# Transformer block: linear attention across heads, GELU and ReLU feed-forward layers

A Trainium2 kernel in raw Bass, and a series of changes to it. Each change is traced through the code, then its result is given.

The kernel sends 32 tiles of 256 tokens through a software pipeline: `run` gives each of the five engines a body that is unrolled for `i` 0 to 4, looped for 5 to 31 and unrolled for 32 to 35, and the stages work on tiles `i` to `i - 4`. SP moves data between HBM and SBUF and re-lays Q, K, V and the attention sums inside SBUF. TensorE transposes through PSUM bank `turn` and multiplies into `wide`, `rows` and `score`, with float32 operands split into high and low float32r parts, and into `summed`, with plain float32 operands. ScalarE, VectorE and GpSimd do activations, splits, masks, normalisation and residual sums. All order between engines comes from counting semaphores that only rise: `after` turns `(sem, tile, k, per)` into a wait for `tile * per + k`, a Python integer in unrolled bodies, where a negative tile gives no wait and a tile past 31 waits for the final count, and a snapped register in the loop.

## The inputs

The reference program's inputs, by name, type and shape:

~~~text
L0_attn_x: float32 [8, 1024, 256]
L0_attn_ln1_w: float32 [256]
L0_attn_ln1_b: float32 [256]
L0_attn_q_w: float32 [256, 256]
L0_attn_q_b: float32 [256]
L0_attn_k_w: float32 [256, 256]
L0_attn_k_b: float32 [256]
L0_attn_v_w: float32 [256, 256]
L0_attn_v_b: float32 [256]
L0_attn_o_w: float32 [256, 256]
L0_attn_o_b: float32 [256]
L0_attn_ln2_w: float32 [256]
L0_attn_ln2_b: float32 [256]
L0_attn_fc_w: float32 [1024, 256]
L0_attn_fc_b: float32 [1024]
L0_attn_proj_w: float32 [256, 1024]
L0_attn_proj_b: float32 [256]
L0_ffn_W1: float32 [256, 1024]
L0_ffn_b1: float32 [1024]
L0_ffn_W2: float32 [1024, 256]
L0_ffn_b2: float32 [256]
~~~

## The kernel

This version passes the check below.

~~~python
from contextlib import ExitStack
import concourse.bass as bass
from concourse import mybir
F32 = mybir.dt.float32
F32R = mybir.dt.float32r
ALU = mybir.AluOpType
ACT = mybir.ActivationFunctionType
P = 128
T = 8192
C = 256
KC = C // P
F = 1024
FB = F // P
H, D = 16, 16
TT = 256
TA = TT // P
NT = T // TT
CH = P // H
NCH = P // CH
EPS = 1e-5
DEPTH = 4
def after(eng, *needs, own=False):
    values = []
    for sem, tile, k, per in needs:
        if isinstance(tile, int):
            if tile >= 0:
                values.append((sem, min(tile, NT - 1) * per + (k if tile < NT else per)))
        else:
            values.append((sem, eng.snap(tile * per + k)))
    for sem, value in values:
        eng.wait_ge(sem, value)
        if own and not isinstance(value, int):
            eng.nop(nofuse=True)
def live(tile):
    return not isinstance(tile, int) or 0 <= tile < NT
def run(eng, body):
    for i in range(DEPTH + 1):
        body(i, True)
    with eng.Fori(DEPTH + 1, NT) as i:
        body(i, False)
    for i in range(NT, NT + DEPTH):
        body(i, True)
def build(nc, x, wqkv, bqkv, ln1w, ln1b, wo, bo, ln2w, ln2b, wfc, bfc, wproj, bproj, w1, b1, w2, b2, ident_in, mask_in, out):
    with ExitStack() as ctx:
        def sb(name, shape, dt=F32):
            return ctx.enter_context(nc.sbuf_tensor(name, shape, dt))
        def sem(name):
            return ctx.enter_context(nc.semaphore(name))
        WQKV = [sb(f"wqkv_{p}", [P, KC, 3 * C], F32R) for p in "hl"]
        WO = [sb(f"wo_{p}", [P, KC, C], F32R) for p in "hl"]
        WFC = [sb(f"wfc_{p}", [P, KC, F], F32R) for p in "hl"]
        WPROJ = [sb(f"wproj_{p}", [P, FB, C], F32R) for p in "hl"]
        W1 = [sb(f"w1_{p}", [P, KC, F], F32R) for p in "hl"]
        W2 = [sb(f"w2_{p}", [P, FB, C], F32R) for p in "hl"]
        ident = sb("ident", [P, P])
        mask = sb("mask", [P, P])
        bqkv_raw = sb("bqkv_raw", [P, 6])
        bfc_raw = sb("bfc_raw", [P, FB])
        qkv_bias = sb("qkv_bias", [P, 6])
        fc_bias = sb("fc_bias", [P, FB])
        b1_sb = sb("b1_sb", [P, FB])
        ln1 = sb("ln1", [P, 2, KC])
        ln2 = sb("ln2", [P, 2, KC])
        bo_rows = sb("bo_rows", [P, C])
        bproj_rows = sb("bproj_rows", [P, C])
        b2_rows = sb("b2_rows", [P, C])
        minus_half = sb("minus_half", [P, TA])
        X = sb("X", [P, TA, C])
        XC = sb("XC", [P, TA, C])
        Y = sb("Y", [P, TA, C])
        X2 = sb("X2", [P, TA, C])
        RES = sb("RES", [P, TA, C])
        X3 = sb("X3", [P, TA, C])
        Z3 = sb("Z3", [P, TA, C])
        X3B = sb("X3B", [P, TA, C])
        OUTB = sb("OUTB", [P, TA, C])
        ZT = [sb(f"zt_{p}", [P, KC, TT], F32R) for p in "hl"]
        Z2T = [sb(f"z2t_{p}", [P, KC, TT], F32R) for p in "hl"]
        Z3T = [sb(f"z3t_{p}", [P, KC, TT], F32R) for p in "hl"]
        HB = [sb(f"hidden_{p}", [P, FB, TT], F32R) for p in "hl"]
        HF = sb("hidden_f32", [P, 2, 2 * TT])
        EXPRELU = sb("exp_relu", [P, 4, TA * KC * P])
        QKH = [sb(f"{n}_hi", [P, TA, KC * P], F32R) for n in "qk"]
        QKL = [sb(f"{n}_lo", [P, TA, KC * P], F32R) for n in "qk"]
        VN = sb("VN", [P, TA, KC * P])
        QD = sb("QD", [P, H * P], F32R)
        KD = sb("KD", [P, H * P], F32R)
        VD = sb("VD", [P, H * P])
        VC = sb("VC", [P, TA * NCH, 2 * D])
        A = sb("A", [P, 4, 4 * P])
        ND = sb("ND", [P, H, 8, 8])
        NN = sb("NN", [P, 4, 2, 64])
        DD = sb("DD", [P, 4, 2, 64])
        AT = sb("AT", [P, TA, KC, P])
        ATH = sb("AT_hi", [P, TA, KC, P], F32R)
        ATL = sb("AT_lo", [P, TA, KC, P], F32R)
        bn = {n: sb(f"bn_{n}", [P, TA, 6]) for n in ("x", "xc", "x2", "x3")}
        mv = {n: sb(f"mv_{n}", [P, TA, 2]) for n in ("x", "xc", "x2", "x3")}
        ve = {n: sb(f"ve_{n}", [P, TA]) for n in ("x", "xc", "x2", "x3")}
        rs = {n: sb(f"rs_{n}", [P, TA]) for n in ("x", "xc", "x2", "x3")}
        sq = sb("sq", [P, TA])
        sv = sb("sv", [P, TA])
        se = sb("se", [P, TA])
        rz1 = sb("rz1", [P, TA])
        rz = sb("rz", [P, TA])
        def bank(name):
            return ctx.enter_context(nc.psum_tensor(name, [P, 512], F32))
        turn = bank("turn")
        wide = [bank("wide_a"), bank("wide_b")]
        rows = bank("rows")
        score = [bank("score_0"), bank("score_1")]
        summed = [bank("summed_0"), bank("summed_1")]
        const_loaded = sem("const_loaded")
        w_loaded = [sem(f"w_loaded_{n}") for n in range(6)]
        w_scaled, w_hi, w_lo, w_bias_sum, w_bias = (sem(n) for n in ("w_scaled", "w_hi", "w_lo", "w_bias_sum", "w_bias"))
        ones_set = sem("ones_set")
        x_loaded = sem("x_loaded")
        xc_loaded = sem("xc_loaded")
        bn_done = {n: sem(f"bn_done_{n}") for n in bn}
        stats = {n: sem(f"stats_{n}") for n in bn}
        scale = {n: sem(f"scale_{n}") for n in bn}
        z_ready, z2_ready, z3_ready = sem("z_ready"), sem("z2_ready"), sem("z3_ready")
        z_turned, z2_turned, z3_turned = sem("z_turned"), sem("z2_turned"), sem("z3_turned")
        zh, z2h, z3h = sem("zh"), sem("z2h"), sem("z3h")
        zl, z2l, z3l = sem("zl"), sem("z2l"), sem("z3l")
        qkv_ready = sem("qkv_ready")
        qk_act = sem("qk_act")
        v_act = sem("v_act")
        qk_made = sem("qk_made")
        qk_hi = sem("qk_hi")
        qk_lo = sem("qk_lo")
        q_moved, k_moved = sem("q_moved"), sem("k_moved")
        v_moved = sem("v_moved")
        v_turned = sem("v_turned")
        vc_ready = sem("vc_ready")
        scored = sem("scored")
        masked = sem("masked")
        a_used = sem("a_used")
        nd_ready = sem("nd_ready")
        num_moved, den_moved = sem("num_moved"), sem("den_moved")
        den_inverted = sem("den_inverted")
        at_made = sem("at_made")
        at_hi, at_lo = sem("at_hi"), sem("at_lo")
        y_ready, yb_ready = sem("y_ready"), sem("yb_ready")
        xc_biased = sem("xc_biased")
        o_ready, x2_ready, res_ready = sem("o_ready"), sem("x2_ready"), sem("res_ready")
        fc_ready, gelu_made, h_hi, h_lo = sem("fc_ready"), sem("gelu_made"), sem("h_hi"), sem("h_lo")
        proj_ready, x3_ready, x3b_ready = sem("proj_ready"), sem("x3_ready"), sem("x3b_ready")
        w1_ready, relu_made, g_hi, g_lo = sem("w1_ready"), sem("relu_made"), sem("g_hi"), sem("g_lo")
        w2_ready, out_ready = sem("w2_ready"), sem("out_ready")
        stored = sem("stored")
        x_rows = x.rearrange("(n p a) c -> n p (a c)", p=P, a=TA)
        x_rows_c = x.rearrange("(n s jj i a) c -> n jj s i (a c)", s=8, jj=2, i=8, a=TA)
        out_rows_c = out.rearrange("(n s jj i a) c -> n jj s i (a c)", s=8, jj=2, i=8, a=TA)
        stage_v = VD[:, :]
        stage_a = A[:, :, :].rearrange("p b n -> p (b n)")
        stage_e = EXPRELU[:, :, :].rearrange("p b n -> p (b n)")
        WEIGHTS = [
            (wqkv, stage_v, KC, 3 * C, WQKV, ln1), (wfc, stage_a, KC, F, WFC, ln2),
            (wproj, stage_e, FB, C, WPROJ, None), (w1, stage_v, KC, F, W1, None),
            (w2, stage_a, FB, C, W2, None), (wo, stage_e, KC, C, WO, None),
        ]
        def staged(n):
            _, stage, blocks, width, _, _ = WEIGHTS[n]
            return stage[:, 0:blocks * width].rearrange("p (k n) -> p k n", k=blocks)
        block = ctx.enter_context(nc.Block())
        @block.sync
        def _(sp):
            consts = [(ident[:], ident_in), (mask[:], mask_in), (ln1[:, 0, :], ln1w), (ln1[:, 1, :], ln1b),
                      (ln2[:, 0, :], ln2w), (ln2[:, 1, :], ln2b), (bqkv_raw[:], bqkv), (bfc_raw[:], bfc), (b1_sb[:], b1),
                      (bo_rows[:], bo.partition_broadcast(P)), (bproj_rows[:], bproj.partition_broadcast(P)),
                      (b2_rows[:], b2.partition_broadcast(P))]
            for n, (source, _, _, _, _, _) in enumerate(WEIGHTS):
                if n == 1:
                    for dst, src in consts:
                        sp.dma_start(dst, src).then_inc(const_loaded, 16)
                if n >= 3:
                    sp.wait_ge(w_lo, n - 2)
                if n == 3:
                    sp.wait_ge(w_bias_sum, 1)
                if n == 4:
                    sp.wait_ge(w_bias_sum, 2)
                sp.dma_start(staged(n), source.rearrange("(k p) n -> p k n", p=P)).then_inc(w_loaded[n], 16)
            sp.wait_ge(const_loaded, 16 * len(consts))
            def body(i, peeled):
                a, q, c, f = i, i - 1, i - 2, i - 4
                if live(c):
                    after(sp, (res_ready, c - 1, 1, 1), own=True)
                    for jj in range(2):
                        sp.dma_start(XC[64 * jj:64 * jj + 64, :, :].rearrange("p a c -> p (a c)"),
                                     x_rows_c[c, jj]).then_inc(xc_loaded, 16)
                    after(sp, (nd_ready, c, 2, 2), (at_made, c - 1, 2, 2), own=True)
                    for j in range(4):
                        for dst, part, moved in ((DD, D, den_moved), (NN, 0, num_moved)):
                            sp.dma_start(dst[:, j, :, :].rearrange("p m t -> p (m t)"),
                                         ND[32 * j + part:32 * j + part + D, :, :, :].rearrange("p h s i -> p (h s i)"))\
                              .then_inc(moved, 16)
                if live(a):
                    after(sp, (z_turned, a - 1, 1, 1), own=True)
                    sp.dma_start(X[:, :, :].rearrange("p a c -> p (a c)"), x_rows[a]).then_inc(x_loaded, 16)
                if live(q):
                    after(sp, (v_act, q, 1, 1), (v_turned, q - 1, 1, 1), own=True)
                    for g in range(TA):
                        sp.dma_start(VD[D * g:D * g + D, :], VN[:, g, :]).then_inc(v_moved, 16)
                    after(sp, (scored, q - 1, 8, 8), own=True)
                    for t, (dst, his, moved) in enumerate(((QD, (0, 2), q_moved), (KD, (0, 1), k_moved))):
                        after(sp, (qk_hi, q, t + 1, 2), own=True)
                        for g in range(TA):
                            for h in his:
                                sp.dma_start(dst[64 * g + D * h:64 * g + D * h + D, :].bitcast(F32),
                                             QKH[t][:, g, :].bitcast(F32)).then_inc(moved, 16)
                    for t, (dst, lo, moved) in enumerate(((QD, 1, q_moved), (KD, 2, k_moved))):
                        after(sp, (qk_lo, q, t + 1, 2), own=True)
                        for g in range(TA):
                            sp.dma_start(dst[64 * g + D * lo:64 * g + D * lo + D, :].bitcast(F32),
                                         QKL[t][:, g, :].bitcast(F32)).then_inc(moved, 16)
                if live(f):
                    after(sp, (out_ready, f, 1, 1), own=True)
                    for jj in range(2):
                        sp.dma_start(out_rows_c[f, jj],
                                     OUTB[64 * jj:64 * jj + 64, :, :].rearrange("p a c -> p (a c)")).then_inc(stored, 16)
            run(sp, body)
            sp.wait_ge(stored, 32 * NT)
        @block.tensor
        def _(pe):
            pe.wait_ge(const_loaded, 16 * 12)
            for n, (b, ln, blocks) in enumerate(((wide[0], ln1, 6), (wide[1], ln2, FB))):
                pe.wait_ge(w_loaded[n], 16)
                for m in range(blocks):
                    for k in range(KC):
                        mm = pe.matmul(b[:, m:m + 1], staged(n)[:, k, P * m:P * m + P], ln[:, 1, k:k + 1],
                                       start=(k == 0), stop=(k == KC - 1))
                mm.then_inc(w_bias_sum, 1)
            pe.wait_ge(w_lo, 6)
            pe.wait_ge(w_bias, 2)
            def product(dst, hi_lo_w, hi_lo_x, parts, last_sem=None):
                passes = [(0, 0), (1, 0), (0, 1)]
                n = len(parts)
                for k, (w, xx) in enumerate(parts):
                    for m, (pw, px) in enumerate(passes):
                        mm = pe.matmul(dst, w(hi_lo_w[pw]), xx(hi_lo_x[px]), start=(k == 0 and m == 0),
                                       stop=(k == n - 1 and m == 2))
                return mm
            def turn_rows(z):
                for g in range(TA):
                    for k in range(KC):
                        mm = pe.transpose(turn[:, TT * k + P * g:TT * k + P * g + P], z[:, g, P * k:P * k + P], ident[:])
                return mm
            def blocks_of(w, zt, first, dst):
                for b in range(2):
                    lo = P * (first + b)
                    mm = product(dst[:, TT * b:TT * b + TT], w, zt,
                                 [(lambda v, k=k: v[:, k, lo:lo + P], lambda v, k=k: v[:, k, :]) for k in range(KC)])
                return mm
            def token_rows(act, w, count, wait_block=None):
                for g in range(TA):
                    dst = rows[:, C * g:C * g + C]
                    for k in range(count):
                        if wait_block and g == 0:
                            wait_block(k)
                        for m, (pa, pw) in enumerate([(0, 0), (1, 0), (0, 1)]):
                            mm = pe.matmul(dst, act(pa, k, g), w[pw][:, k, :], start=(k == 0 and m == 0),
                                           stop=(k == count - 1 and m == 2))
                return mm
            def chunks(n):
                g, k = n % 2, n // 2
                for c, i in enumerate((2 * k, 2 * k + 1, 8 + 2 * k, 8 + 2 * k + 1)):
                    yield g, c, i, 2 * g + i // 8, i % 4
            def body(i, peeled):
                q, b, m, f = i - 1, i - 2, i - 3, i - 4
                def scores(n):
                    if n == 0:
                        after(pe, (q_moved, b, 96, 96), (k_moved, b, 96, 96), (masked, b - 1, 7, 8))
                    elif n == 1:
                        after(pe, (masked, b - 1, 8, 8))
                    else:
                        after(pe, (masked, b, n - 1, 8))
                    for g, c, ch, _, _ in chunks(n):
                        mm = pe.matmul(score[g][:, P * c:P * c + P], KD[64 * g:64 * g + 3 * D, ch:H * P:NCH],
                                       QD[64 * g:64 * g + 3 * D, ch:H * P:NCH], start=True, stop=True)
                    mm.then_inc(scored, 1)
                def weighted(n):
                    if n == 0:
                        after(pe, (vc_ready, b, 1, 1), (masked, b, 1, 8), (nd_ready, b - 1, 1, 2))
                    elif n == 4:
                        after(pe, (masked, b, 5, 8), (nd_ready, b - 1, 2, 2))
                    else:
                        after(pe, (masked, b, n + 1, 8))
                    for g, c, ch, j, place in chunks(n):
                        mm = pe.matmul(summed[n // 4][32 * j:32 * j + 32, P * place:P * place + P], VC[:, NCH * g + ch, :],
                                       A[:, n % 4, P * c:P * c + P], start=True, stop=True)
                    mm.then_inc(a_used, 1)
                def turn_z2():
                    extra = [(z3l, f - 1, 1, 1)] if peeled else []
                    after(pe, (z2_ready, m, 1, 1), (vc_ready, b, 1, 1), *extra)
                    turn_rows(X2).then_inc(z2_turned, 1)
                if live(b):
                    scores(0)
                    scores(1)
                    for n in range(8):
                        weighted(n)
                        if n + 2 < 8:
                            scores(n + 2)
                        if n == 3 and live(m):
                            turn_z2()
                elif live(m):
                    turn_z2()
                if live(q):
                    extra = [(vc_ready, q - 1, 1, 1)] if peeled else []
                    after(pe, (z_ready, q, 1, 1), (z2l, m, 1, 1), *extra)
                    turn_rows(X).then_inc(z_turned, 1)
                if live(m):
                    for n in range(4):
                        if n == 0:
                            extra = [(v_act, q - 1, 1, 1), (gelu_made, m - 1, 4, 4)] if peeled else []
                            after(pe, (z2l, m, 1, 1), (relu_made, f - 1, 4, 4), *extra)
                        elif n >= 2:
                            after(pe, (gelu_made, m, n - 1, 4))
                        blocks_of(WFC, Z2T, 2 * n, wide[n % 2]).then_inc(fc_ready, 1)
                if live(f):
                    extra = [(z2l, m, 1, 1), (z3l, f - 1, 1, 1)] if peeled else []
                    after(pe, (z3_ready, f, 1, 1), (zl, q, 1, 1), *extra)
                    turn_rows(Z3).then_inc(z3_turned, 1)
                if live(q):
                    for t in range(3):
                        if t == 0:
                            extra = [(v_act, q - 1, 1, 1)] if peeled else []
                            after(pe, (zl, q, 1, 1), (gelu_made, m, 3, 4), *extra)
                        elif t == 1:
                            after(pe, (gelu_made, m, 4, 4))
                        else:
                            after(pe, (qk_act, q, 1, 2))
                        blocks_of(WQKV, ZT, 2 * t, wide[t % 2]).then_inc(qkv_ready, 1)
                if live(m):
                    extra = [(x2_ready, b - 1, 1, 1)] if peeled else []
                    after(pe, (out_ready, f - 1, 1, 1), *extra)
                    def h_block(k):
                        if k % 2 == 0:
                            after(pe, (h_lo, m, k // 2 + 1, 4))
                    token_rows(lambda part, k, g: HB[part][:, k, P * g:P * g + P], WPROJ, FB, h_block).then_inc(proj_ready, 1)
                if live(f):
                    for n in range(4):
                        if n == 0:
                            extra = [(gelu_made, m, 4, 4), (relu_made, f - 1, 4, 4)] if peeled else []
                            after(pe, (z3l, f, 1, 1), (qk_act, q, 2, 2), *extra)
                        elif n == 1:
                            after(pe, (v_act, q, 1, 1))
                        else:
                            after(pe, (relu_made, f, n - 1, 4))
                        blocks_of(W1, Z3T, 2 * n, wide[(n + 1) % 2]).then_inc(w1_ready, 1)
                if live(b):
                    after(pe, (at_hi, b, 1, 1), (at_lo, b, 1, 1), (x3_ready, m, 1, 1))
                    token_rows(lambda part, k, g: (ATH, ATL)[part][:, g, k, :], WO, KC).then_inc(o_ready, 1)
                if live(q):
                    extra = [(zl, q, 1, 1)] if peeled else []
                    after(pe, (v_moved, q, 32, 32), (z3l, f, 1, 1), *extra, own=True)
                    for ch in range(NCH):
                        mm = pe.transpose(turn[:, TA * D * ch:TA * D * ch + TA * D], VD[0:TA * D, ch:H * P:NCH],
                                          ident[0:TA * D, 0:TA * D])
                    mm.then_inc(v_turned, 1)
                if live(f):
                    extra = [(x3_ready, m, 1, 1), (out_ready, f - 1, 1, 1)] if peeled else []
                    after(pe, (x2_ready, b, 1, 1), *extra)
                    def g_block(k):
                        if k % 2 == 0:
                            after(pe, (g_lo, f, k // 2 + 1, 4))
                    token_rows(lambda part, k, g: HB[part][:, k, P * g:P * g + P], W2, FB, g_block).then_inc(w2_ready, 1)
            run(pe, body)
        @block.scalar
        def _(act):
            for n, (_, _, _, _, w, ln) in enumerate(WEIGHTS):
                act.wait_ge(w_loaded[n], 16)
                if ln is not None:
                    act.wait_ge(w_scaled, n + 1)
                act.activation(w[0][:], staged(n), ACT.Copy).then_inc(w_hi, 1)
            act.wait_ge(w_bias, 2)
            act.wait_ge(const_loaded, 16 * 12)
            def body(i, peeled):
                q, b, m, f = i - 1, i - 2, i - 3, i - 4
                def sums(u):
                    after(act, (a_used, b, 4 * u + 4, 8), *([(num_moved, b - 1, 64, 64), (den_moved, b - 1, 64, 64)] if u == 0 else []))
                    act.activation(ND[:, :, :, 4 * u:4 * u + 4].rearrange("p h s i -> p i h s"),
                                   summed[u][:, :].rearrange("p (i h s) -> p i h s", i=4, h=H), ACT.Copy).then_inc(nd_ready, 1)
                def hi_part(dst, turned, tile, readers, signal):
                    after(act, (turned, tile, 1, 1), *readers)
                    act.activation(dst[:, :, :].rearrange("p k t -> p (k t)"), turn[:, :], ACT.Copy).then_inc(signal, 1)
                if live(b):
                    sums(0)
                if live(m):
                    hi_part(Z2T[0], z2_turned, m, [(fc_ready, m - 1, 4, 4)], z2h)
                if live(b):
                    sums(1)
                if live(q):
                    hi_part(ZT[0], z_turned, q, [(qkv_ready, q - 1, 3, 3)], zh)
                if live(m):
                    for n in range(4):
                        extra = [(h_lo, m - 1, 4, 4)] if peeled and n < 2 else []
                        free = (g_lo, f - 1, 4, 4) if n < 2 else (h_lo, m, n - 1, 4)
                        after(act, (fc_ready, m, n + 1, 4), free, *extra)
                        for k in range(2):
                            ins = act.activation(HF[:, n % 2, TT * k:TT * k + TT], wide[n % 2][:, TT * k:TT * k + TT], ACT.Gelu,
                                                 bias=fc_bias[:, 2 * n + k:2 * n + k + 1])
                        ins.then_inc(gelu_made, 1)
                if live(f):
                    hi_part(Z3T[0], z3_turned, f, [(w1_ready, f - 1, 4, 4)], z3h)
                if live(q):
                    for t in range(2):
                        after(act, (qkv_ready, q, t + 1, 3), (qk_lo, q - 1, t + 1, 2))
                        for s, fn in ((0, ACT.Exp), (2, ACT.Relu)):
                            for k in range(KC):
                                ins = act.activation(
                                    EXPRELU[:, t + s, :].rearrange("p (g m t) -> p g m t", g=TA, m=KC)[:, :, k, :],
                                    wide[t % 2][:, TT * k:TT * k + TT].rearrange("p (g t) -> p g t", g=TA), fn,
                                    bias=qkv_bias[:, 2 * t + k:2 * t + k + 1])
                        ins.then_inc(qk_act, 1)
                    after(act, (qkv_ready, q, 3, 3), (v_moved, q - 1, 32, 32))
                    for k in range(KC):
                        ins = act.activation(VN[:, :, :].rearrange("p g (m t) -> p g m t", m=KC)[:, :, k, :],
                                             wide[0][:, TT * k:TT * k + TT].rearrange("p (g t) -> p g t", g=TA), ACT.Identity,
                                             bias=qkv_bias[:, 4 + k:5 + k])
                    ins.then_inc(v_act, 1)
                    for t, moved in enumerate((q_moved, k_moved)):
                        after(act, (qk_made, q, t + 1, 2), (moved, q - 1, 96, 96))
                        act.activation(QKH[t][:, :, :].rearrange("p g n -> p (g n)"), EXPRELU[:, t, :], ACT.Copy).then_inc(qk_hi, 1)
                if live(b):
                    after(act, (at_made, b, 2, 2), (o_ready, b - 1, 1, 1))
                    act.activation(ATH[:, :, :, :].rearrange("p g m t -> p (g m t)"),
                                   AT[:, :, :, :].rearrange("p g m t -> p (g m t)"), ACT.Copy).then_inc(at_hi, 1)
                if live(f):
                    for n in range(4):
                        extra = [(g_lo, f - 1, 4, 4)] if peeled and n < 2 else []
                        free = (h_lo, m, n + 3, 4) if n < 2 else (g_lo, f, n - 1, 4)
                        after(act, (w1_ready, f, n + 1, 4), free, *extra)
                        for k in range(2):
                            ins = act.activation(HF[:, n % 2, TT * k:TT * k + TT], wide[(n + 1) % 2][:, TT * k:TT * k + TT], ACT.Relu,
                                                 bias=b1_sb[:, 2 * n + k:2 * n + k + 1])
                        ins.then_inc(relu_made, 1)
                if live(q):
                    after(act, (v_turned, q, 1, 1), (a_used, q - 1, 8, 8))
                    act.activation(VC[:, :, 0:D].rearrange("p (g c) e -> p c g e", g=TA),
                                   turn[:, :].rearrange("p (c g e) -> p c g e", g=TA, e=D), ACT.Copy).then_inc(vc_ready, 1)
            run(act, body)
        @block.gpsimd
        def _(pool):
            pool.memset(minus_half[:], -0.5).then_inc(ones_set, 1)
            pool.memset(VC[:, :, D:2 * D], 1.0).then_inc(ones_set, 1)
            pool.wait_ge(const_loaded, 16 * 12)
            pool.wait_ge(ones_set, 2)
            def body(i, peeled):
                a, b, m, f = i, i - 2, i - 3, i - 4
                def inverse_root(n, tile, per):
                    after(pool, (stats[n], tile, 1, 1), own=True)
                    pool.tensor_scalar(ve[n][:], mv[n][:, :, 1], EPS, None, ALU.add).then_inc(scale[n], 1)
                    after(pool, (scale[n], tile, 1, per), own=True)
                    pool.tensor_tensor(rs[n][:], ve[n][:], minus_half[:], ALU.pow).then_inc(scale[n], 1)
                def hidden_hi(tile, n, made, readers, signal):
                    after(pool, (made, tile, n + 1, 4), *readers, own=True)
                    pool.tensor_copy(HB[0][:, 2 * n:2 * n + 2, :].rearrange("p k t -> p (k t)"), HF[:, n % 2, :]).then_inc(signal, 1)
                if live(m):
                    for n in range(4):
                        extra = [(proj_ready, m - 1, 1, 1)] if peeled else []
                        hidden_hi(m, n, gelu_made, [(w2_ready, f - 1, 1, 1), *extra] if n == 0 else [], h_hi)
                if live(b):
                    inverse_root("xc", b, 2)
                    after(pool, (y_ready, b, 1, 1), own=True)
                    for g in range(TA):
                        ins = pool.tensor_tensor(Y[:, g, :], Y[:, g, :], bo_rows[:], ALU.add)
                    ins.then_inc(yb_ready, 1)
                    for g in range(TA):
                        ins = pool.tensor_tensor(XC[:, g, :], XC[:, g, :], bproj_rows[:], ALU.add)
                    ins.then_inc(xc_biased, 1)
                if live(m):
                    inverse_root("x3", m, 2)
                if live(a):
                    inverse_root("x", a, 7)
                    after(pool, (scale["x"], a, 2, 7), own=True)
                    pool.tensor_tensor(sq[:], rs["x"][:], rs["x"][:], ALU.mult).then_inc(scale["x"], 1)
                    after(pool, (scale["x"], a, 3, 7), own=True)
                    pool.tensor_tensor(sv[:], sq[:], mv["x"][:, :, 1], ALU.mult).then_inc(scale["x"], 1)
                    after(pool, (scale["x"], a, 4, 7), own=True)
                    pool.tensor_scalar(se[:], sv[:], EPS, None, ALU.add).then_inc(scale["x"], 1)
                    after(pool, (scale["x"], a, 5, 7), own=True)
                    pool.tensor_tensor(rz1[:], se[:], minus_half[:], ALU.pow).then_inc(scale["x"], 1)
                    after(pool, (scale["x"], a, 6, 7), own=True)
                    pool.tensor_tensor(rz[:], rz1[:], rs["x"][:], ALU.mult).then_inc(scale["x"], 1)
                if live(f):
                    for n in range(4):
                        extra = [(w2_ready, f - 1, 1, 1)] if peeled else []
                        hidden_hi(f, n, relu_made, [(proj_ready, m, 1, 1), *extra] if n == 0 else [], g_hi)
                if live(b):
                    inverse_root("x2", b, 2)
                    after(pool, (x2_ready, b, 1, 1), (xc_biased, b, 1, 1), (x3_ready, m, 1, 1), own=True)
                    pool.tensor_tensor(RES[:].rearrange("p a c -> p (a c)"), X2[:].rearrange("p a c -> p (a c)"),
                                       XC[:].rearrange("p a c -> p (a c)"), ALU.add).then_inc(res_ready, 1)
                if live(m):
                    after(pool, (x3_ready, m, 1, 1), (out_ready, f, 1, 1), own=True)
                    for g in range(TA):
                        ins = pool.tensor_tensor(X3B[:, g, :], X3[:, g, :], b2_rows[:], ALU.add)
                    ins.then_inc(x3b_ready, 1)
            run(pool, body)
        @block.vector
        def _(dve):
            dve.wait_ge(const_loaded, 16 * 12)
            for n, (_, _, blocks, width, w, ln) in enumerate(WEIGHTS):
                dve.wait_ge(w_loaded[n], 16)
                if ln is not None:
                    dve.wait_ge(w_bias_sum, n + 1)
                    for k in range(KC):
                        ins = dve.tensor_scalar(staged(n)[:, k, :], staged(n)[:, k, :], ln[:, 0, k:k + 1], None, ALU.mult)
                    ins.then_inc(w_scaled, 1)
                    raw, dst, cols = ((bqkv_raw, qkv_bias, 6), (bfc_raw, fc_bias, FB))[n]
                    dve.tensor_tensor(dst[:], wide[n][:, 0:cols], raw[:], ALU.add).then_inc(w_bias, 1)
                    dve.wait_ge(w_scaled, n + 1)
                dve.wait_ge(w_hi, n + 1)
                dve.tensor_tensor(w[1][:], staged(n), w[0][:].bitcast(F32), ALU.subtract).then_inc(w_lo, 1)
            mask4 = bass.AP(mask[:].tensor, 0, [[P, P], [0, 4], [1, P]])
            def body(i, peeled):
                a, q, b, m, f = i, i - 1, i - 2, i - 3, i - 4
                def masks(n):
                    used = (a_used, b, n - 3, 8) if n >= 4 else (a_used, b - 1, n + 5, 8)
                    after(dve, (scored, b, n + 1, 8), used)
                    dve.tensor_tensor(A[:, n % 4, :].rearrange("p (c r) -> p c r", c=4),
                                      score[n % 2][:, :].rearrange("p (c r) -> p c r", c=4), mask4, ALU.mult).then_inc(masked, 1)
                def lo_part(dst, hi, hi_sem, tile, readers, signal):
                    after(dve, (hi_sem, tile, 1, 1), *readers)
                    dve.tensor_tensor(dst[:, :, :].rearrange("p k t -> p (k t)"), turn[:, :],
                                      hi[:, :, :].rearrange("p k t -> p (k t)").bitcast(F32), ALU.subtract).then_inc(signal, 1)
                def hidden_lo(tile, n, hi_sem, signal):
                    after(dve, (hi_sem, tile, n + 1, 4))
                    dve.tensor_tensor(HB[1][:, 2 * n:2 * n + 2, :].rearrange("p k t -> p (k t)"), HF[:, n % 2, :],
                                      HB[0][:, 2 * n:2 * n + 2, :].rearrange("p k t -> p (k t)").bitcast(F32),
                                      ALU.subtract).then_inc(signal, 1)
                def statistics(n, src, tile, source_sem, per):
                    after(dve, (source_sem, tile, per, per), own=True)
                    for g in range(TA):
                        ins = dve.bn_stats(bn[n][:, g, :], src[:, g, :])
                    ins.then_inc(bn_done[n], 1)
                    after(dve, (bn_done[n], tile, 1, 1), own=True)
                    for g in range(TA):
                        ins = dve.bn_aggr(mv[n][:, g, :], bn[n][:, g, :])
                    ins.then_inc(stats[n], 1)
                def normalise(dst, src, n, r, signal):
                    for g in range(TA):
                        ins = dve.tensor_scalar(dst[:, g, :], src[:, g, :], mv[n][:, g, 0:1], r[:, g:g + 1],
                                                ALU.subtract, ALU.mult)
                    ins.then_inc(signal, 1)
                if live(b):
                    for n in range(6):
                        masks(n)
                if live(m):
                    lo_part(Z2T[1], Z2T[0], z2h, m, [(fc_ready, m - 1, 4, 4)], z2l)
                if live(b):
                    masks(6)
                    masks(7)
                if live(q):
                    lo_part(ZT[1], ZT[0], zh, q, [(qkv_ready, q - 1, 3, 3)], zl)
                if live(m):
                    for n in range(4):
                        hidden_lo(m, n, h_hi, h_lo)
                if live(f):
                    lo_part(Z3T[1], Z3T[0], z3h, f, [(w1_ready, f - 1, 4, 4)], z3l)
                if live(b):
                    statistics("xc", XC, b, xc_loaded, 32)
                if live(q):
                    for t in range(2):
                        after(dve, (qk_act, q, t + 1, 2))
                        dve.scalar_tensor_tensor(EXPRELU[:, t, :], EXPRELU[:, t, :], 1.0, EXPRELU[:, 2 + t, :],
                                                 ALU.min, ALU.add).then_inc(qk_made, 1)
                    for t, moved in enumerate((q_moved, k_moved)):
                        after(dve, (qk_hi, q, t + 1, 2), (moved, q - 1, 96, 96))
                        dve.tensor_tensor(QKL[t][:, :, :].rearrange("p g n -> p (g n)"), EXPRELU[:, t, :],
                                          QKH[t][:, :, :].rearrange("p g n -> p (g n)").bitcast(F32),
                                          ALU.subtract).then_inc(qk_lo, 1)
                if live(b):
                    after(dve, (scale["xc"], b, 2, 2), (x2_ready, b - 1, 1, 1))
                    normalise(Y, XC, "xc", rs["xc"], y_ready)
                    after(dve, (den_moved, b, 64, 64))
                    dve.reciprocal(DD[:].rearrange("p j m t -> p (j m t)"), DD[:].rearrange("p j m t -> p (j m t)"))\
                       .then_inc(den_inverted, 1)
                    after(dve, (num_moved, b, 64, 64), (den_inverted, b, 1, 1), (at_hi, b - 1, 1, 1), (at_lo, b - 1, 1, 1))
                    for g in range(TA):
                        dve.tensor_tensor(AT[:, g, :, :].rearrange("p m (j t) -> p j m t", j=2), NN[:, 2 * g:2 * g + 2, :, :],
                                          DD[:, 2 * g:2 * g + 2, :, :], ALU.mult).then_inc(at_made, 1)
                    after(dve, (at_hi, b, 1, 1), (o_ready, b - 1, 1, 1))
                    dve.tensor_tensor(ATL[:].rearrange("p g m t -> p (g m t)"), AT[:].rearrange("p g m t -> p (g m t)"),
                                      ATH[:].rearrange("p g m t -> p (g m t)").bitcast(F32), ALU.subtract).then_inc(at_lo, 1)
                if live(m):
                    after(dve, (proj_ready, m, 1, 1), (res_ready, m, 1, 1), (x3b_ready, m - 1, 1, 1), (z3_ready, m - 1, 1, 1))
                    dve.tensor_tensor(X3[:].rearrange("p a c -> p (a c)"), rows[:, :], RES[:].rearrange("p a c -> p (a c)"),
                                      ALU.add).then_inc(x3_ready, 1)
                    statistics("x3", X3, m, x3_ready, 1)
                if live(a):
                    statistics("x", X, a, x_loaded, 16)
                if live(m):
                    after(dve, (scale["x3"], m, 2, 2), (z3_turned, m - 1, 1, 1))
                    normalise(Z3, X3, "x3", rs["x3"], z3_ready)
                if live(a):
                    after(dve, (scale["x"], a, 7, 7))
                    normalise(X, X, "x", rz, z_ready)
                if live(f):
                    for n in range(4):
                        hidden_lo(f, n, g_hi, g_lo)
                if live(b):
                    after(dve, (o_ready, b, 1, 1), (yb_ready, b, 1, 1), (z2_turned, b - 1, 1, 1))
                    dve.tensor_tensor(X2[:].rearrange("p a c -> p (a c)"), rows[:, :], Y[:].rearrange("p a c -> p (a c)"),
                                      ALU.add).then_inc(x2_ready, 1)
                    statistics("x2", X2, b, x2_ready, 1)
                if live(f):
                    after(dve, (w2_ready, f, 1, 1), (x3b_ready, f, 1, 1), (stored, f - 1, 32, 32))
                    dve.tensor_tensor(OUTB[:].rearrange("p a c -> p (a c)"), rows[:, :], X3B[:].rearrange("p a c -> p (a c)"),
                                      ALU.add).then_inc(out_ready, 1)
                if live(b):
                    after(dve, (scale["x2"], b, 2, 2), (res_ready, b, 1, 1))
                    normalise(X2, X2, "x2", rs["x2"], z2_ready)
            run(dve, body)
def kernel(**inputs):
    import numpy as np
    import concourse.bacc as bacc
    from concourse.bass_utils import run_bass_kernel_spmd
    def channels(w, axis):
        w = np.moveaxis(np.asarray(w), axis, 0)
        w = w.reshape((H // 2, 2, D) + w.shape[1:])
        w = np.moveaxis(w, 0, 2).reshape((C,) + w.shape[3:])
        return np.ascontiguousarray(np.moveaxis(w, 0, axis))
    def columns(v):
        return np.ascontiguousarray(np.asarray(v).reshape(-1, P).T)
    g = lambda name: np.asarray(inputs["L0_" + name])
    qkv = ("q", "k", "v")
    r = np.arange(P)
    arrays = {
        "x": np.ascontiguousarray(g("attn_x").reshape(T, C)),
        "wqkv": np.ascontiguousarray(np.concatenate([channels(g(f"attn_{n}_w"), 0).T for n in qkv], axis=1)),
        "bqkv": np.ascontiguousarray(np.concatenate([columns(channels(g(f"attn_{n}_b"), 0)) for n in qkv], axis=1)),
        "ln1w": columns(g("attn_ln1_w")), "ln1b": columns(g("attn_ln1_b")),
        "wo": np.ascontiguousarray(channels(g("attn_o_w"), 1).T), "bo": g("attn_o_b"),
        "ln2w": columns(g("attn_ln2_w")), "ln2b": columns(g("attn_ln2_b")),
        "wfc": np.ascontiguousarray(g("attn_fc_w").T), "bfc": columns(g("attn_fc_b")),
        "wproj": np.ascontiguousarray(g("attn_proj_w").T), "bproj": g("attn_proj_b"),
        "w1": np.ascontiguousarray(g("ffn_W1")), "b1": columns(g("ffn_b1")),
        "w2": np.ascontiguousarray(g("ffn_W2")), "b2": g("ffn_b2"),
        "ident": np.eye(P, dtype=np.float32),
        "mask": (r[:, None] % CH == r[None, :] % CH).astype(np.float32),
    }
    nc = bacc.Bacc("TRN2", target_bir_lowering=False, num_devices=1)
    args = [nc.dram_tensor(f"in_{name}", a.shape, mybir.dt.from_np(a.dtype), kind="ExternalInput").ap() for name, a in arrays.items()]
    result = nc.dram_tensor("result", (T, C), F32, kind="ExternalOutput").ap()
    build(nc, *args, result)
    got = run_bass_kernel_spmd(nc, [{f"in_{n}": a for n, a in arrays.items()}], core_ids=[0])
    return got.results[0]["result"].reshape(8, T // 8, C)
~~~

## The check

Each version is built for the chip and then run in the instruction-level simulator with its race detector on. The run must end, and the outputs must be finite and agree with the reference within bounds. A version can fail by a data race (a PSUM bank conflict among them), a semaphore race, a deadlock, NaN or inf, wrong values, a read of memory that it has not written, or a refusal by the build. The simulator fills memory that was never written with NaN and refuses most reads of bytes that still belong to an earlier tile.

## Change 1, to the kernel above

~~~diff
--- before.py
+++ after.py
@@ -189,7 +189,7 @@
                     for jj in range(2):
                         sp.dma_start(XC[64 * jj:64 * jj + 64, :, :].rearrange("p a c -> p (a c)"),
                                      x_rows_c[c, jj]).then_inc(xc_loaded, 16)
-                    after(sp, (nd_ready, c, 2, 2), (at_made, c - 1, 2, 2), own=True)
+                    after(sp, (nd_ready, c, 2, 2), (at_made, c - 1, 2, 2))
                     for j in range(4):
                         for dst, part, moved in ((DD, D, den_moved), (NN, 0, num_moved)):
                             sp.dma_start(dst[:, j, :, :].rearrange("p m t -> p (m t)"),
~~~

The change drops `own=True` from the SP call of `after` that precedes the `DD` and `NN` loads, so no `nop` follows its register-valued waits inside the loop. Two things are to be checked: whether the bare waits on `nd_ready` and `at_made` still hold back all eight loads, and whether these loads, with addresses that do not depend on the loop index, can directly follow a register-valued wait.

Inside the loop `c` is `i - 2`, so `after` snaps 2c + 2 for `nd_ready` and 2c for `at_made`, and issues both `wait_ge` calls ahead of the eight `sp.dma_start` calls (four `j`, two destinations). ScalarE posts `nd_ready` once in `sums(0)` and once in `sums(1)`, so 2c + 2 means that both halves of `ND` for tile c are written. VectorE posts `at_made` once per `g`, so 2c means that both products of tile c - 1 have read `NN` and `DD`. Neither count ever falls, so past the second wait both conditions stand for all eight loads.

The Trainium skill, "DMA: Bandwidth & Descriptors", says that a DMA's semaphore wait happens on the issuing sequencer before dispatch. SP therefore dispatches no load until both waits have passed. The removed `nop` carried neither a wait nor an increment. The slices of `DD`, `NN` and `ND` use only `j` and `part`, Python integers, so the loads use no register that the waits use.

Verdict: it passes the check.

Result: the version passed the check.

## Change 2, to the kernel above

~~~diff
--- before.py
+++ after.py
@@ -437,8 +437,7 @@
                         ins.then_inc(relu_made, 1)
                 if live(q):
                     after(act, (v_turned, q, 1, 1), (a_used, q - 1, 8, 8))
-                    act.activation(VC[:, :, 0:D].rearrange("p (g c) e -> p c g e", g=TA),
-                                   turn[:, :].rearrange("p (c g e) -> p c g e", g=TA, e=D), ACT.Copy).then_inc(vc_ready, 1)
+                    act.activation(VC[:, :, 0:D], turn[:, :].rearrange("p (c e) -> p c e", e=D), ACT.Copy).then_inc(vc_ready, 1)
             run(act, body)
         @block.gpsimd
         def _(pool):
~~~

The change replaces the rearranged copy from `turn` into `VC[:, :, 0:D]` with one that keeps the column order of `turn`. Two things are to be checked: whether the V transposes leave `turn` in the block order in which `weighted` reads `VC[:, NCH * g + ch, :]`, and whether the copy still fills all `TA * NCH` blocks without touching the ones in `VC[:, :, D:2 * D]`.

SP copies `VN[:, g, :]` into `VD[D * g:D * g + D, :]`, so `VD` rows 0 to 15 hold group 0 and rows 16 to 31 hold group 1. Each transpose turns all 32 rows of one chunk into `turn[:, TA * D * ch:TA * D * ch + TA * D]`. Value `e` of chunk ch and group g thus lies at column 32ch + 16g + e, which makes it 16-column block 2ch + g. The new copy moves block n of `turn` to block n of `VC`, while `weighted` reads `VC[:, NCH * g + ch, :]`, block 16g + ch. The two indices agree only when ch = 15g, which is 2 of the 32 blocks. Group 0, chunk 1, for example, reads block 1, which holds chunk 0 of group 1.

The copy does cover 32 blocks of 16 columns, all 512 columns of `turn`, and it leaves columns 16 to 31 of each block at 1.0. The denominators are therefore right, but in 30 blocks the scores in `A` weight V of other tokens. The numerators are finite and wrong, and the error passes through `AT` into the output.

Verdict: it gives wrong values.

Result: the version gave wrong values.

~~~text
output 0 (8, 1024, 256): relative error 4.527e-01 (under 2e-2 is asked for); farthest at (2, 881, 190): -0.24434322118759155 for 6.952915191650391
~~~

## Change 3, to the kernel above

~~~diff
--- before.py
+++ after.py
@@ -210,7 +210,7 @@
                                 sp.dma_start(dst[64 * g + D * h:64 * g + D * h + D, :].bitcast(F32),
                                              QKH[t][:, g, :].bitcast(F32)).then_inc(moved, 16)
                     for t, (dst, lo, moved) in enumerate(((QD, 1, q_moved), (KD, 2, k_moved))):
-                        after(sp, (qk_lo, q, t + 1, 2), own=True)
+                        after(sp, (qk_lo, q, t + 1, 2))
                         for g in range(TA):
                             sp.dma_start(dst[64 * g + D * lo:64 * g + D * lo + D, :].bitcast(F32),
                                          QKL[t][:, g, :].bitcast(F32)).then_inc(moved, 16)
~~~

The change drops `own=True` from the SP waits on `qk_lo`, so no `nop` stands between each register-valued wait and the copies out of `QKL[t]`. Two things are to be checked: whether a register-valued wait can directly precede these copies, whose addresses are the same for every tile, and whether both copies of each `t` still start only after the `qk_lo` signal for that `QKL[t]`.

In the loop `q` is `i - 1`, and each `t` snaps 2q + t + 1, issues one `wait_ge` on `qk_lo`, and then issues two `sp.dma_start` calls. The wait is taken by SP's sequencer before it dispatches what follows, because the DMA engines do not test semaphores. The `nop` that stood between them neither waited nor signalled. Source `QKL[t][:, g, :]` and destination `dst[64 * g + D * lo:64 * g + D * lo + D, :]` are fixed by Python integers, so no register feeds the copies' addresses.

VectorE writes `QKL[0]` and then `QKL[1]`, with one `qk_lo` increment each, and its queue is strict FIFO. Count 2q + 1 therefore means that `QKL[0]` of tile q is complete, and 2q + 2 that `QKL[1]` is. Both `g` copies stand after the wait for their own `t`. The rows of `QD` and `KD` they overwrite are free, because the earlier SP wait on `scored` reached 8q. VectorE rewrites `QKL[t]` only after that tensor's 96 is posted: four high copies give 64 and these two give 32.

Verdict: it passes the check.

Result: the version passed the check.

## Change 4, on top of change 1

~~~diff
--- before.py
+++ after.py
@@ -29,8 +29,8 @@
             values.append((sem, eng.snap(tile * per + k)))
     for sem, value in values:
         eng.wait_ge(sem, value)
-        if own and not isinstance(value, int):
-            eng.nop(nofuse=True)
+    if own and any(not isinstance(value, int) for _, value in values):
+        eng.nop(nofuse=True)
 def live(tile):
     return not isinstance(tile, int) or 0 <= tile < NT
 def run(eng, body):
@@ -199,18 +199,18 @@
                     after(sp, (z_turned, a - 1, 1, 1), own=True)
                     sp.dma_start(X[:, :, :].rearrange("p a c -> p (a c)"), x_rows[a]).then_inc(x_loaded, 16)
                 if live(q):
-                    after(sp, (v_act, q, 1, 1), (v_turned, q - 1, 1, 1), own=True)
-                    for g in range(TA):
-                        sp.dma_start(VD[D * g:D * g + D, :], VN[:, g, :]).then_inc(v_moved, 16)
-                    after(sp, (scored, q - 1, 8, 8), own=True)
+                    after(sp, (v_act, q, 1, 1), (v_turned, q - 1, 1, 1))
+                    for g in range(TA):
+                        sp.dma_start(VD[64 * g:64 * g + D, :], VN[:, g, :]).then_inc(v_moved, 16)
+                    after(sp, (scored, q - 1, 8, 8))
                     for t, (dst, his, moved) in enumerate(((QD, (0, 2), q_moved), (KD, (0, 1), k_moved))):
-                        after(sp, (qk_hi, q, t + 1, 2), own=True)
+                        after(sp, (qk_hi, q, t + 1, 2))
                         for g in range(TA):
                             for h in his:
                                 sp.dma_start(dst[64 * g + D * h:64 * g + D * h + D, :].bitcast(F32),
                                              QKH[t][:, g, :].bitcast(F32)).then_inc(moved, 16)
                     for t, (dst, lo, moved) in enumerate(((QD, 1, q_moved), (KD, 2, k_moved))):
-                        after(sp, (qk_lo, q, t + 1, 2), own=True)
+                        after(sp, (qk_lo, q, t + 1, 2))
                         for g in range(TA):
                             sp.dma_start(dst[64 * g + D * lo:64 * g + D * lo + D, :].bitcast(F32),
                                          QKL[t][:, g, :].bitcast(F32)).then_inc(moved, 16)
@@ -354,9 +354,11 @@
                 if live(q):
                     extra = [(zl, q, 1, 1)] if peeled else []
                     after(pe, (v_moved, q, 32, 32), (z3l, f, 1, 1), *extra, own=True)
-                    for ch in range(NCH):
-                        mm = pe.transpose(turn[:, TA * D * ch:TA * D * ch + TA * D], VD[0:TA * D, ch:H * P:NCH],
-                                          ident[0:TA * D, 0:TA * D])
+                    for g in range(TA):
+                        for ch in range(NCH):
+                            c = NCH * g + ch
+                            mm = pe.transpose(turn[:, D * c:D * c + D], VD[64 * g:64 * g + D, ch:H * P:NCH],
+                                              ident[64 * g:64 * g + D, 64 * g:64 * g + D])
                     mm.then_inc(v_turned, 1)
                 if live(f):
                     extra = [(x3_ready, m, 1, 1), (out_ready, f - 1, 1, 1)] if peeled else []
@@ -437,8 +439,7 @@
                         ins.then_inc(relu_made, 1)
                 if live(q):
                     after(act, (v_turned, q, 1, 1), (a_used, q - 1, 8, 8))
-                    act.activation(VC[:, :, 0:D].rearrange("p (g c) e -> p c g e", g=TA),
-                                   turn[:, :].rearrange("p (c g e) -> p c g e", g=TA, e=D), ACT.Copy).then_inc(vc_ready, 1)
+                    act.activation(VC[:, :, 0:D], turn[:, :].rearrange("p (c e) -> p c e", e=D), ACT.Copy).then_inc(vc_ready, 1)
             run(act, body)
         @block.gpsimd
         def _(pool):
~~~

The change issues one `nop` per `own` call, drops `own` from four SP calls of `after`, moves V's second group to `VD` row 64, transposes each group separately and copies `turn` straight into `VC`. Two things are to be checked: whether transposes from two row groups may write bank `turn` in the order `VC` is read, and whether the bare SP waits still guard the `VD`, `QD` and `KD` copies.

The new loop runs `g` outside `ch`: 16 transposes read `VD[0:16]` into columns 0 to 255 of `turn`, then 16 read `VD[64:80]` into columns 256 to 511. Column `D * c` with `c = NCH * g + ch` is the block that `weighted` reads, and `ident[64:80, 64:80]` is a diagonal block, so the order of V is right. The operands start at partitions 0 and 64, however, which puts the two groups on different 32-row tiles of the array. The last transpose of group 0 writes columns 240 to 255 and the first of group 1 writes columns 256 to 271, both on all 128 partitions of the one bank, with no wait between them.

The Trainium skill, "PSUM — Partial Sum Buffer", says that writes from different row tiles may not access one bank and quadrant at the same time, and that four or more fp32 columns raise the collision error. Each transpose here writes 16. Starting in program order does not keep them from overlapping.

The bare SP waits still stop SP before the `VD`, `QD` and `KD` copies. The two groups still race in `turn`, first for tile 0.

Verdict: it fails with a data race.

Result: the version failed with a data race.

~~~text
PsumBankConflict: PSUM bank conflict (core 0): PE WRITE(turn) and the earlier PE WRITE(turn) both use PSUM bank 0, partitions 0-31, and nothing orders them: the earlier instruction is PE instruction #84 and engine PE is only synchronized with PE instructions through #68. PSUM collision: two Tensor Engine matmuls from different row tiles (stationary operands at SBUF partitions 0 and 64, tiling mode 32x128) write the same PSUM bank quadrant (partitions 0-127 and 0-127) without ordering. The PE array runs different row tiles of one tiling mode concurrently; on trn2 this is NRT error 1004 (PSUM_COLLISION) at 4 or more fp32 columns per matmul and silently wrong sums at 1-2 columns. Order the two with a semaphore wait, or put them on different banks. (neuron-cc's scheduler fences such pairs, in a pass concourse does not run; Tile serializes the accesses to each PSUM bank.)
[cut]
~~~

## Change 5, to the kernel above

~~~diff
--- before.py
+++ after.py
@@ -185,7 +185,7 @@
             def body(i, peeled):
                 a, q, c, f = i, i - 1, i - 2, i - 4
                 if live(c):
-                    after(sp, (res_ready, c - 1, 1, 1), own=True)
+                    after(sp, (res_ready, c - 1, 1, 1))
                     for jj in range(2):
                         sp.dma_start(XC[64 * jj:64 * jj + 64, :, :].rearrange("p a c -> p (a c)"),
                                      x_rows_c[c, jj]).then_inc(xc_loaded, 16)
~~~

The change drops `own=True` from the SP wait on `res_ready` before the two `XC` loads, so no `nop` follows that wait in the loop. Two things are to be checked: whether a load whose source `x_rows_c[c, jj]` is addressed by the loop index can directly follow a register-valued wait, and whether both loads still start only after the previous tile's last read of `XC`.

The source `x_rows_c[c, jj]` takes `c`, which is `i - 2`, from SP's loop index, and the wait compares `res_ready` with a separately snapped value, (c - 1) + 1 = c. The loop index keeps its value throughout the trip and a `nop` writes no register, so the address is the same without it. The source belongs to the input `x`, which no instruction writes. SP's sequencer takes the wait before it dispatches a DMA, so both loads, issued after it, stay behind it.

GpSimd posts `res_ready` once per tile, when the add of `X2` and `XC` into `RES` completes. That add waits for `xc_biased`, posted after `bproj_rows` is added into `XC`, and the bias add follows GpSimd's wait on `y_ready`. VectorE posts `y_ready` after `normalise(Y, XC, ...)`, whose scale was derived from the `bn_stats` reads of `XC`. Count c therefore means that every read and the in-place write of `XC` for tile c - 1 are over. VectorE then waits for 32 more on `xc_loaded`, 16 from each load.

Verdict: it passes the check.

Result: the version passed the check.

## Change 6, to the kernel above

~~~diff
--- before.py
+++ after.py
@@ -215,7 +215,7 @@
                             sp.dma_start(dst[64 * g + D * lo:64 * g + D * lo + D, :].bitcast(F32),
                                          QKL[t][:, g, :].bitcast(F32)).then_inc(moved, 16)
                 if live(f):
-                    after(sp, (out_ready, f, 1, 1), own=True)
+                    after(sp, (out_ready, f, 1, 1))
                     for jj in range(2):
                         sp.dma_start(out_rows_c[f, jj],
                                      OUTB[64 * jj:64 * jj + 64, :, :].rearrange("p a c -> p (a c)")).then_inc(stored, 16)
~~~

The change drops `own=True` from the SP wait on `out_ready` before the two stores of `OUTB`, so no `nop` follows that wait in the loop. Two things are to be checked: whether a store whose destination `out_rows_c[f, jj]` is addressed by the loop index can directly follow a register-valued wait, and whether both stores still read `OUTB` only after the `out_ready` signal of tile `f`.

The destination `out_rows_c[f, jj]` is addressed with `f`, which is `i - 4`, a value of SP's loop index, while the wait on `out_ready` uses its own snapped value f + 1. A `nop` changes neither register, so each store goes to the same rows of `out` with or without it. The semaphore wait is taken on SP before a DMA is dispatched, and both `sp.dma_start` calls follow it in SP's stream.

VectorE posts `out_ready` once per tile, on the instruction that adds `rows` and `X3B` into `OUTB`. Count f + 1 therefore means that all of `OUTB` for tile f is written when the two 64-partition stores begin to read it. The next write of `OUTB`, for tile f + 1, waits for `stored` to reach 32f + 32. Each tile's two stores add 16 each, and tile f + 1 can post nothing before that write, so the count proves both stores of tile f complete. The closing `sp.wait_ge(stored, 32 * NT)` asks for 1024, which is 32 tiles of 32.

Verdict: it passes the check.

Result: the version passed the check.
